# A change to a kernel

A Trainium2 kernel in Tile. Each change is traced through the code before it is run; then its result is given, and at the end why.

## The inputs

From the reference program:

~~~python
kernel_name = 'mk_adaln_d1_jaxref_r8_268de6'
~~~

The reference program's inputs, by name, type and shape:

~~~text
L0_attn_x: float32 [4, 512, 128]
L0_attn_norm_w: float32 [128]
L0_attn_in_w: float32 [512, 128]
L0_attn_in_b: float32 [512]
L0_attn_dwa_k: float32 [256, 1, 4]
L0_attn_dwa_b: float32 [256]
L0_attn_A: float32 [256, 16]
L0_attn_Bm: float32 [16, 256]
L0_attn_sym_k: float32 [256, 1, 9]
L0_attn_sym_b: float32 [256]
L0_attn_pw_w: float32 [256, 256]
L0_attn_pw_b: float32 [256]
L0_attn_ha_w: float32 [128, 256]
L0_attn_ha_b: float32 [128]
L0_attn_hb_w: float32 [128, 256]
L0_attn_hb_b: float32 [128]
L0_attn_fuse_w: float32 [256, 256]
L0_attn_fuse_b: float32 [256]
L0_attn_out_w: float32 [128, 256]
L0_attn_out_b: float32 [128]
L0_ffn_router_w: float32 [160, 128]
L0_ffn_expert_bias: float32 [160]
L0_ffn_w_gate: float32 [160, 64, 128]
L0_ffn_w_down: float32 [160, 128, 64]
L0_ffn_w_gate_shared: float32 [64, 128]
L0_ffn_w_down_shared: float32 [128, 64]
L0_c: float32 [4, 128]
L0_wmod: float32 [128, 768]
~~~

## The kernel

This version passes the check below. Parts that the changes do not touch are left out, as marked.

~~~python
from contextlib import ExitStack
import concourse.bass as bass
import concourse.tile as tile
from concourse import mybir
from concourse._compat import with_exitstack
from concourse.bass import ds, ts
from concourse.masks import make_identity
F32 = mybir.dt.float32
BF16 = mybir.dt.bfloat16
I32 = mybir.dt.int32
U32 = mybir.dt.uint32
AF = mybir.ActivationFunctionType
ALU = mybir.AluOpType
AX = mybir.AxisListType
PSUM = bass.MemoryType.PSUM
P = 128
B, L, D = 4, 512, 128
DI, DS, DC = 256, 16, 4
KS = 2 * DC + 1
PAD = KS // 2
E, INTER, TOPK = 160, 64, 8
ROUTED_SCALE = 2.5
BLK = 64
NPAIR = E // 2
NOV = 56
GP = 8
OWN = E * BLK
ROWS = OWN + NOV * P
NGO = NPAIR // GP
NCH, ECH = 4, E // 4
JCH = ECH // 2
NT = L // P
VECS = {}
MATS = {}
def _columns(table, widths):
    at = 0
# ... lines 37 to 57 left out
def adaln_block(
    ctx: ExitStack, tc: tile.TileContext, x_rows, vecs, wmod, mats, lines, w_gd, w_dsT, w_ov, out_rows
):
    nc = tc.nc
# ... lines 62 to 75 stand in the diff
    nc.sync.dma_start(vec, vecs)
    load_x(0)
    wmod_sb = moe.tile([P, 6 * D], F32, tag="yg", name="wmod_sb")
    nc.scalar.dma_start(wmod_sb, wmod)
    mat0 = moe.tile([P, NMAT - NKEEP], F32, tag="w", name="mat0", bufs=3)
    nc.sync.dma_start(mat0, mats[:, ds(NKEEP, NMAT - NKEEP)])
    mat = const.tile([P, NKEEP], F32, name="mat")
    nc.sync.dma_start(mat, mats[:, 0:NKEEP])
    line = const.tile([1, E + D], F32, name="line")
    nc.scalar.dma_start(line, lines)
# ... lines 86 to 96 stand in the diff
        tables.append(t)
        t = dram.tile([ROWS, D], F32, tag=f"result{i}", name=f"result{i}")
        results.append(t)
# ... lines 100 to 106 stand in the diff
        at = VECS[name].start + i
        return vec[:, at : at + 1]
    def m(name):
        at = MATS[name]
        if at.start < NKEEP:
            return mat[:, at]
        return mat0[:, at.start - NKEEP : at.stop - NKEEP]
    ident = const.tile([P, P], F32, name="ident")
    make_identity(nc, ident)
    ones = const.tile([1, P], F32, name="ones")
# ... lines 117 to 121 left out
    ones16 = const.tile([P, P], BF16, name="ones16")
    nc.vector.memset(ones16, 1.0)
    tri = const.tile([P, P], BF16, name="tri")
# ... lines 125 to 127 left out
    i_e = work.tile([P, E], I32, tag="k1", name="i_e")
    nc.gpsimd.iota(i_e, pattern=[[1, E]], base=0, channel_multiplier=0)
    i_q = const.tile([P, 1], I32, name="i_q")
    nc.gpsimd.iota(i_q, pattern=[[0, 1]], base=0, channel_multiplier=1)
    key_own = const.tile([P, E], F32, name="key_own")
# ... lines 133 to 136 left out
    iota_q = const.tile([P, 1], F32, name="iota_q")
    nc.vector.tensor_copy(iota_q, i_q)
    ones_e = const.tile([P, E], F32, name="ones_e")
    nc.vector.memset(ones_e, 1.0)
    vals, lows = [], []
    for i in range(2):
        t = const.tile([P, 2, L + 2 * PAD], F32, tag=f"vals{i}", name=f"vals{i}")
        nc.vector.memset(t[:, :, 0:PAD], 0.0)
        nc.vector.memset(t[:, :, PAD + L :], 0.0)
        vals.append(t)
        t = const.tile([P, L], F32, tag=f"low{i}", name=f"low{i}")
        nc.vector.memset(t[:, 0:2], 0.0)
        nc.vector.memset(t[:, L - 2 : L], 0.0)
        lows.append(t)
    short = const.tile([1, 2], I32, name="short")
    silu_c = const.tile([P, B], F32, name="silu_c")
    nc.scalar.activation(silu_c, vec[:, VECS["cT"]], AF.Silu)
# ... lines 154 to 178 stand in the diff
    ha_wT = m("ha_wT").rearrange("p (c f) -> p c f", c=2)
# ... lines 180 to 185 stand in the diff
    nc.vector.memset(taps, 0.0)
    for c in range(2):
        for k in range(DC):
            nc.vector.tensor_scalar_mul(taps[:, c, ds(32 * k, DS)], A[:, c, :], v("dwa_k", c * DC + k))
# ... lines 190 to 328 stand in the diff
                nc.tensor.matmul(pl[:, ts(i, E)], h2f[:, ts(t, P)], m("router_wT"), start=False, stop=True)
# ... lines 330 to 353 stand in the diff
            was = halves[b // 2]
            nc.vector.scalar_tensor_tensor(new, n, P - 1.0 - BLK, was["cap"], ALU.add, ALU.subtract)
        nc.vector.tensor_single_scalar(new, new, 7, ALU.logical_shift_right)
        nc.vector.tensor_tensor_scan(
            cum, ones_e, new, 0.0 if b % 2 == 0 else was["cum"][:, E - 1 : E], ALU.mult, ALU.add
        )
        nc.vector.tensor_sub(away, cum, new)
        if b % 2:
            nc.vector.tensor_sub(away, away, was["new"])
# ... lines 363 to 411 stand in the diff
                nc.vector.scalar_tensor_tensor(k1, rank, float(BLK), both(away), ALU.is_ge, ALU.mult)
            else:
                nc.vector.scalar_tensor_tensor(k1, rank, -float(BLK), both(was["cap"]), ALU.add, ALU.is_ge)
                nc.vector.tensor_mul(k1, k1, both(away))
            nc.vector.tensor_add(k1, k1, rank)
            nc.vector.tensor_add(k1, k1, both(key_at))
# ... lines 418 to 465 stand in the diff
                    out=tables[b // 2], out_offset=bass.IndirectOffsetOnAxis(ap=slot_in[:, t, k : k + 1], axis=0),
                    in_=h2[:, t, :], in_offset=None, bounds_check=ROWS - 1, oob_is_err=False,
# ... lines 468 to 475 stand in the diff
        return w
    def experts(s):
# ... lines 478 to 551 stand in the diff
                overflow_blocks(g - NGO + NOV // GP)
    def combine(b):
        slot, wk, base = ready[b]
        out_sb = work.tile([P, NT, D], F32, tag="out_sb", name=f"out_sb{b}", bufs=2)
        for t in range(NT):
            yk = moe.tile([P, TOPK, D], F32, tag="yk", name=f"yk{b}_{t}", bufs=3)
            for k in range(TOPK):
# ... lines 559 to 562 left out
            acc = out_sb[:, t, :]
            nc.vector.tensor_scalar_mul(acc, yk[:, 0, :], wk[:, t, 0:1])
            for k in range(1, TOPK):
                nc.vector.scalar_tensor_tensor(acc, yk[:, k, :], wk[:, t, k : k + 1], acc, ALU.mult, ALU.add)
            nc.vector.tensor_mul(acc, acc, gb_tok[:, b, :])
            nc.vector.tensor_add(acc, acc, base[:, t, :])
        stores.append((b, out_sb))
    stores = []
    def store():
        for b, out_sb in stores:
# ... lines 573 to 586 stand in the diff
            )
            nc.vector.tensor_reduce(tot[:, t : t + 1], top, AX.X, ALU.add)
        nc.vector.scalar_tensor_tensor(comb, comb, 0.0, prob, ALU.is_lt, ALU.mult)
        nc.vector.tensor_scalar_add(tot, tot, 1e-9)
# ... lines 591 to 625 stand in the diff
        nc.vector.tensor_mul(out_sb, pt, wide(gb_tok[:, b, :]))
        nc.vector.tensor_add(out_sb, out_sb, ready[b][2])
        nc.sync.dma_start(rows_of(out_rows, b), out_sb)
    mixer_and_router(0)
# ... lines 630 to 635 left out
    experts(0)
    combine(0)
    combine(1)
    experts(1)
    store()
    combine(2)
    combine(3)
# ... lines 643 to 658 stand in the diff
    import numpy as np
    import concourse.bacc as bacc
    from concourse.bass_utils import run_bass_kernel_spmd
    a = {k[3:].removeprefix("attn_").removeprefix("ffn_"): np.asarray(v) for k, v in inputs.items()}
    def col(v, n):
        return v.reshape(n, P, -1).transpose(1, 0, 2).reshape(P, -1)
    vec = {
        "cT": a["c"].T, "norm_w": col(a["norm_w"], 1), "in_b": col(a["in_b"], 4),
        "dwa_k": col(a["dwa_k"], 2), "dwa_b": col(a["dwa_b"], 2), "sym_k": col(a["sym_k"], 2),
        "sym_b": col(a["sym_b"], 2), "pw_b": col(a["pw_b"], 2), "ha_b": col(a["ha_b"], 1),
        "hb_b": col(a["hb_b"], 1), "fuse_b": col(a["fuse_b"], 2),
    }
    mats = {
        "in_wT": a["in_w"].T, "A": col(a["A"], 2), "BmT": col(a["Bm"].T, 2), "pw_w": col(a["pw_w"], 2),
        "ha_wT": col(a["ha_w"].T, 2), "hb_wT": col(a["hb_w"].T, 2), "fuse_wT": col(a["fuse_w"].T, 2),
        "out_wT": col(a["out_w"].T, 2), "router_wT": a["router_w"].T, "w_gsT": a["w_gate_shared"].T,
    }
# ... lines 676 to 681 stand in the diff
        "vecs": np.concatenate([vec[k] for k in VECS], axis=1),
        "wmod": a["wmod"],
        "mats": np.concatenate([mats[k] for k in MATS], axis=1),
        "lines": np.concatenate([a["expert_bias"], a["out_b"]])[None, :],
        "w_gd": w_gd.reshape(NGO, GP, P, 2 * P).transpose(0, 2, 1, 3).reshape(NGO, P, GP * 2 * P),
        "w_dsT": a["w_down_shared"].T,
        "w_ov": np.concatenate([w_d2, w_g, w_d2], axis=2),
# ... lines 689 to 691 left out
    args = [
        nc.dram_tensor(k, v.shape, mybir.dt.from_np(v.dtype), kind="ExternalInput").ap()
        for k, v in arrays.items()
    ]
    args.append(nc.dram_tensor("out", (B * L, D), F32, kind="ExternalOutput").ap())
# ... lines 697 to 700 left out
~~~

## The check

Each version is built for the chip and then run in the instruction-level simulator with its race detector on. The run must end, and the outputs must be finite and agree with the reference within bounds. A version can fail by a data race, a semaphore race, a deadlock, NaN or inf, wrong values, a read of memory that it has not written, or a refusal by the build. The simulator fills memory that was never written with NaN and refuses most reads of bytes that still belong to an earlier tile. Tile gives a tile its slot at its first write; tiles of one tag take their slots in the order in which the code first writes them, while other ready work may be reordered; a deadlock over slots is found when the kernel is built.

## Change 1, to the kernel above

~~~diff
--- before.py
+++ after.py
@@ -62,14 +62,21 @@
     const = ctx.enter_context(tc.tile_pool(name="const", bufs=1))
     work = ctx.enter_context(tc.tile_pool(name="work", bufs=2))
     moe = ctx.enter_context(tc.tile_pool(name="moe", bufs=2))
-    ps_a = ctx.enter_context(tc.tile_pool(name="ps_a", bufs=3, space=PSUM))
-    ps_e = ctx.enter_context(tc.tile_pool(name="ps_e", bufs=5, space=PSUM))
+    ps_m = [ctx.enter_context(tc.tile_pool(name=f"ps_m{i}", bufs=2, space=PSUM)) for i in range(2)]
+    ps_x = ctx.enter_context(tc.tile_pool(name="ps_x", bufs=1, space=PSUM))
+    ps_y = ctx.enter_context(tc.tile_pool(name="ps_y", bufs=2, space=PSUM))
     dram = ctx.enter_context(tc.tile_pool(name="dram", bufs=1, space=bass.MemoryType.DRAM))
     def rows_of(t, b):
         return t[ds(b * L, L), :].rearrange("(t p) f -> p t f", t=NT)
     x_sb = []
+    def bank(i, name):
+        return ps_m[i % 2].tile([P, 512], F32, tag="a", name=name)
+    def tiles(ap):
+        return ap.rearrange("p (t f) -> p t f", t=NT)
+    def own(b, shape, dtype, tag, name):
+        return work.tile(shape, dtype, tag=f"{tag}{b % 2}", name=f"{name}_{b}", bufs=1)
     def load_x(b):
-        t = work.tile([P, NT, D], F32, tag="x", name=f"x{b}")
+        t = own(b, [P, NT, D], F32, "x", "x")
         nc.sync.dma_start(t, rows_of(x_rows, b))
         x_sb.append(t)
     vec = const.tile([P, NVEC], F32, name="vec")
@@ -86,11 +93,8 @@
     wds = const.tile([INTER, D], F32, name="wds")
     nc.scalar.dma_start(wds, w_dsT)
     load_x(1)
-    hz = []
-    for i in range(3):
-        t = const.tile([P, 4, P], F32, tag=f"hz{i}", name=f"hz{i}")
-        nc.vector.memset(t, 0.0)
-        hz.append(t)
+    zero = const.tile([P, 4 * D], F32, name="zero")
+    nc.vector.memset(zero, 0.0)
     tables, results = [], []
     for i in range(2):
         t = dram.tile([ROWS, D], F32, tag=f"table{i}", name=f"table{i}")
@@ -100,7 +104,7 @@
     def clear(i):
         nc.sync.dma_start(
             tables[i].rearrange("(p i r) f -> p i (r f)", p=P, r=4),
-            hz[i].rearrange("p c r -> p (c r)").unsqueeze(1).to_broadcast([P, ROWS // P // 4, 4 * D]),
+            zero.unsqueeze(1).to_broadcast([P, ROWS // P // 4, 4 * D]),
         )
     clear(0)
     def v(name, i=0):
@@ -154,25 +158,30 @@
     silu_t = const.tile([P, B, P], F32, name="silu_t")
     nc.vector.tensor_copy(silu_t, silu_c.unsqueeze(2).to_broadcast([P, B, P]))
     gb_tok = const.tile([P, B, D], F32, name="gb_tok")
-    mods = []
     def modulation(b):
-        mod = work.tile([P, 6, D], F32, tag="mod", name=f"mod{b}")
+        mod = own(b, [P, 6, D], F32, "mod", "mod")
         for i in range(2):
-            pm = ps_a.tile([P, 512], F32, tag="a", name=f"pm{b}_{i}")
-            nc.tensor.matmul(pm[:, 0 : 3 * D], silu_t[:, b, :], wmod_all[:, ds(i * 3 * D, 3 * D)], start=True, stop=True)
+            pm = bank(b, f"pm{b}_{i}")
+            nc.tensor.matmul(pm[:, 0 : 3 * D], silu_t[:, b, :], wmod_sb[:, ds(i * 3 * D, 3 * D)], start=True, stop=True)
             nc.scalar.copy(mod[:, ds(3 * i, 3), :].rearrange("p k f -> p (k f)"), pm[:, 0 : 3 * D])
-        halves = mod.rearrange("p (h k) f -> p h k f", h=2)
-        nc.vector.tensor_scalar_add(halves[:, :, 1, :], halves[:, :, 1, :], 1.0)
-        g = halves[:, :, 2, :]
-        sign = work.tile([P, 2, D], F32, tag="u", name=f"sign{b}")
+        parts = mod.rearrange("p (h k) f -> p h k f", h=2)
+        nc.vector.tensor_scalar_add(parts[:, :, 1, :], parts[:, :, 1, :], 1.0)
+        g = parts[:, :, 2, :]
+        sign = own(b, [P, 2, D], F32, "fm", "sign")
         nc.vector.tensor_scalar(sign, g, 0.0, 2.0, ALU.is_ge, ALU.mult)
-        size = work.tile([P, 2, D], F32, tag="u", name=f"size{b}")
+        size = own(b, [P, 2, D], F32, "prob", "size")
         nc.vector.scalar_tensor_tensor(size, g, -1.0, g, ALU.mult, ALU.max)
         nc.vector.tensor_scalar_max(size, size, 0.25)
         nc.vector.scalar_tensor_tensor(g, sign, -1.0, size, ALU.add, ALU.mult)
         nc.vector.tensor_copy(gb_tok[:, b, :], mod[:, 5, :])
         return mod
-    wmod_all = wmod_sb
+    mods = [modulation(b) for b in range(2)]
+    pm = bank(1, "pm_f")
+    for i in range(2):
+        nc.tensor.matmul(pm[:, ds(i * B, B)], wmod_sb[:, ds((3 + i) * D, D)], silu_c, start=True, stop=True)
+    mod_f = const.tile([P, 2 * B], F32, name="mod_f")
+    nc.vector.tensor_copy(mod_f, pm[:, 0 : 2 * B])
+    nc.vector.tensor_scalar_add(mod_f[:, B:], mod_f[:, B:], 1.0)
     BmT = m("BmT").rearrange("p (c s) -> p c s", c=2)
     A = m("A").rearrange("p (c s) -> p c s", c=2)
     pw_w = m("pw_w").rearrange("p (c d) -> p c d", c=2)
@@ -180,6 +189,10 @@
     hb_wT = m("hb_wT").rearrange("p (c f) -> p c f", c=2)
     fuse_wT = m("fuse_wT").rearrange("p (c o) -> p c o", c=2)
     out_wT = m("out_wT").rearrange("p (c o) -> p c o", c=2)
+    pf = bank(1, "pf0")
+    nc.tensor.matmul(pf[:, 0:D], ones, line[:, E : E + D], start=True, stop=True)
+    out_bt = const.tile([P, D], F32, name="out_bt")
+    nc.vector.tensor_copy(out_bt, pf[:, 0:D])
     in_wn = const.tile([P, 2 * DI], F32, name="in_wn")
     nc.vector.tensor_scalar_mul(in_wn, m("in_wT"), v("norm_w"))
     taps = const.tile([P, 2, P], F32, name="taps")
@@ -190,139 +203,148 @@
     dia = const.tile([P, KS, P], F32, name="dia")
     for k in range(KS):
         nc.vector.tensor_scalar_mul(dia[:, k, :], ident, v("sym_k", k))
-    pf = ps_a.tile([P, 512], F32, tag="a", name="pf")
+    pf = bank(1, "pf")
     for c in range(2):
         nc.tensor.matmul(pf[:, 0:DS], ha_wT[:, c, :], BmT[:, c, :], start=(c == 0), stop=(c == 1))
     g1 = work.tile([P, DC, 32], F32, tag="g1", name="g1", bufs=1)
     nc.vector.memset(g1, 0.0)
     nc.vector.tensor_copy(g1[:, :, 0:DS], pf[:, 0:DS].unsqueeze(1).to_broadcast([P, DC, DS]))
-    pf = ps_a.tile([P, 512], F32, tag="a", name="pf2")
+    pf = bank(1, "pf2")
     for c in range(2):
         nc.tensor.matmul(pf[:, 0:DI], hb_wT[:, c, :], pw_w[:, c, :], start=(c == 0), stop=(c == 1))
     hpw = work.tile([P, DI], F32, tag="hpw", name="hpw", bufs=1)
     nc.vector.tensor_copy(hpw, pf[:, 0:DI])
-    pf = ps_a.tile([P, 512], F32, tag="a", name="pf3")
+    pf = bank(1, "pf3")
     for c in range(2):
         nc.tensor.matmul(pf[:, 0:1], hb_wT[:, c, :], v("pw_b", c), start=(c == 0), stop=(c == 1))
     bias_b = const.tile([P, 1], F32, name="bias_b")
     nc.vector.tensor_add(bias_b, pf[:, 0:1], v("hb_b"))
-    pf = ps_a.tile([P, 512], F32, tag="a", name="pf4")
+    pf = bank(1, "pf4")
     nc.tensor.matmul(pf[:, 0:DI], g1.rearrange("p k s -> p (k s)"), fuse_wT[:, 0, :], start=True, stop=True)
     w_low = const.tile([P, DI], F32, name="w_low")
     nc.vector.tensor_copy(w_low, pf[:, 0:DI])
     w_sym = const.tile([P, 2, DI], F32, name="w_sym")
     for c in range(2):
-        pf = ps_a.tile([P, 512], F32, tag="a", name=f"pf5_{c}")
+        pf = bank(1, f"pf5_{c}")
         nc.tensor.matmul(pf[:, 0:DI], hpw[:, ts(c, P)], fuse_wT[:, 1, :], start=True, stop=True)
         nc.vector.tensor_copy(w_sym[:, c, :], pf[:, 0:DI])
-    pf = ps_a.tile([P, 512], F32, tag="a", name="pf7")
+    pf = bank(1, "pf7")
     for c in range(2):
         nc.tensor.matmul(pf[0:DS, 0:1], A[:, c, :], v("dwa_b", c), start=(c == 0), stop=(c == 1))
     bias_l = const.tile([DS, 1], F32, name="bias_l")
     nc.vector.tensor_copy(bias_l, pf[0:DS, 0:1])
     bias_y = const.tile([P, 2], F32, name="bias_y")
     for c in range(2):
-        pf = ps_a.tile([P, 512], F32, tag="a", name=f"pf6_{c}")
+        pf = bank(1, f"pf6_{c}")
         nc.tensor.matmul(pf[:, 0:1], fuse_wT[:, 0, ts(c, P)], v("ha_b"), start=True, stop=False)
         nc.tensor.matmul(pf[:, 0:1], w_low[0:DS, ts(c, P)], bias_l, start=False, stop=False)
         nc.tensor.matmul(pf[:, 0:1], fuse_wT[:, 1, ts(c, P)], bias_b, start=False, stop=True)
         nc.vector.tensor_add(bias_y[:, c : c + 1], pf[:, 0:1], v("fuse_b", c))
     def wide(ap):
         return ap.unsqueeze(1).to_broadcast([P, NT, D])
-    def modulated_norm(x, scale, shift, name):
-        st = work.tile([P, NT, 6], F32, tag="st", name=f"st_{name}")
-        mv = work.tile([P, NT, 2], F32, tag="mv", name=f"mv_{name}")
+    def normed(b, x, name):
+        st = own(b, [P, NT, 6], F32, "st", f"st_{name}")
+        mv = own(b, [P, NT, 2], F32, "mv", f"mv_{name}")
         for t in range(NT):
             nc.vector.bn_stats(st[:, t, :], x[:, t, :])
             nc.vector.bn_aggr(mv[:, t, :], st[:, t, :])
-        rs = work.tile([P, NT], F32, tag="rs", name=f"rs_{name}")
+        rs = own(b, [P, NT], F32, "rs", f"rs_{name}")
         nc.scalar.activation(rs, mv[:, :, 1], AF.Sqrt, bias=eps_ln)
         nc.vector.reciprocal(rs, rs)
-        off = work.tile([P, NT], F32, tag="off", name=f"off_{name}")
+        off = own(b, [P, NT], F32, "off", f"off_{name}")
         nc.vector.scalar_tensor_tensor(off, mv[:, :, 0], -1.0, rs, ALU.mult, ALU.mult)
-        h = work.tile([P, NT, D], F32, tag="u", name=f"u_{name}")
+        u = own(b, [P, NT, D], F32, "u", f"u_{name}")
         for t in range(NT):
             nc.scalar.activation(
-                h[:, t, :], x[:, t, :], AF.Identity, bias=off[:, t : t + 1], scale=rs[:, t : t + 1]
+                u[:, t, :], x[:, t, :], AF.Identity, bias=off[:, t : t + 1], scale=rs[:, t : t + 1]
             )
-        nc.vector.tensor_mul(h, h, wide(scale))
-        out = work.tile([P, NT, D], F32, tag=f"out_{name[0]}", name=f"out_{name}")
-        nc.vector.tensor_add(out, h, wide(shift))
-        return out
-    def feature_major(x, name):
-        px = ps_a.tile([P, 512], F32, tag="a", name=f"px_{name}")
-        for t in range(NT):
-            nc.tensor.transpose(px[:, ts(t, P)], x[:, t, :], ident)
-        out = work.tile([P, L], F32, tag="fm", name=f"fm_{name}")
-        nc.scalar.copy(out, px)
-        return out
+        return u
     ready, halves, keep = {}, {}, {}
     def mixer_and_router(b):
         x = x_sb[b]
-        mod = modulation(b)
-        h = modulated_norm(x, mod[:, 1, :], mod[:, 0, :], f"a{b}")
-        ssq = work.tile([P, NT], F32, tag="ssq", name=f"ssq{b}")
-        hn = work.tile([P, NT, D], F32, tag="u", name=f"hn{b}")
+        mod = mods[b] if b < 2 else modulation(b)
+        u = normed(b, x, "a")
+        h = own(b, [P, NT, D], F32, "h", "h")
+        nc.vector.tensor_mul(u, u, wide(mod[:, 1, :]))
+        nc.vector.tensor_add(h, u, wide(mod[:, 0, :]))
+        ssq = own(b, [P, NT], F32, "ssq", "ssq")
+        hn = own(b, [P, NT, D], F32, "u", "hn")
         for t in range(NT):
             nc.scalar.activation(hn[:, t, :], h[:, t, :], AF.Square, accum_out=ssq[:, t : t + 1])
-        rr = work.tile([P, NT], F32, tag="rs", name=f"rr{b}")
+        rr = own(b, [P, NT], F32, "rs", "rr")
         nc.scalar.activation(rr, ssq, AF.Sqrt, bias=eps_rms, scale=1.0 / D)
         nc.vector.reciprocal(rr, rr)
+        px = bank(b, f"px_h{b}")
         for t in range(NT):
             nc.scalar.activation(hn[:, t, :], h[:, t, :], AF.Copy, scale=rr[:, t : t + 1])
-        hf = feature_major(hn, f"h{b}")
+            nc.tensor.transpose(px[:, ts(t, P)], hn[:, t, :], ident)
+        hf = own(b, [P, L], F32, "fm", "hf")
+        nc.scalar.copy(hf, px)
+        val, low = vals[b % 2], lows[b % 2]
+        def project(o):
+            ph = bank(b, f"ph{b}_{o}")
+            nc.tensor.matmul(ph, in_wn[:, ts(o, P)], hf, start=True, stop=True)
+            return ph
+        for c in range(2):
+            nc.scalar.activation(val[:, c, PAD : PAD + L], project(2 + c), AF.Identity, bias=v("in_b", 2 + c))
+        out_bg = own(b, [P, D], F32, "out_bg", "out_bg")
+        nc.vector.tensor_mul(out_bg, out_bt, mod[:, 2, :])
         nc.vector.tensor_mul(h, h, wide(mod[:, 2, :]))
-        nc.vector.tensor_add(h, h, x)
-        out_wg = work.tile([P, 2, D], F32, tag="out_wg", name=f"out_wg{b}")
+        out_wg = own(b, [P, 2, D], F32, "out_wg", "out_wg")
         nc.vector.tensor_mul(out_wg, out_wT, mod[:, 2, :].unsqueeze(1).to_broadcast([P, 2, D]))
-        out_bg = work.tile([1, D], F32, tag="out_bg", name=f"out_bg{b}")
-        nc.vector.tensor_mul(out_bg, line[:, E : E + D], mod[0:1, 2, :])
-        val, low = vals[b % 2], lows[b % 2]
-        gate = work.tile([P, 2, L], F32, tag="gate", name=f"gate{b}")
-        for o in (2, 3, 0, 1):
-            ph = ps_a.tile([P, 512], F32, tag="a", name=f"ph{b}_{o}")
-            nc.tensor.matmul(ph, in_wn[:, ts(o, P)], hf, start=True, stop=True)
-            if o < 2:
-                nc.scalar.activation(gate[:, o, :], ph, AF.Sigmoid, bias=v("in_b", o))
-            else:
-                nc.scalar.activation(val[:, o - 2, PAD : PAD + L], ph, AF.Identity, bias=v("in_b", o))
-        s = work.tile([P, 2, L], F32, tag="s", name=f"s{b}")
-        pc = ps_a.tile([P, 512], F32, tag="a", name=f"pc{b}")
-        for k in range(KS):
-            nc.tensor.matmul(pc, dia[:, k, :], val[:, 0, k : k + L], start=(k == 0), stop=(k == KS - 1))
-        nc.vector.tensor_scalar(s[:, 1, :], val[:, 1, 0:L], v("sym_k", KS), v("sym_b", 1), ALU.mult, ALU.add)
-        for k in range(1, KS):
-            nc.vector.scalar_tensor_tensor(
-                s[:, 1, :], val[:, 1, k : k + L], v("sym_k", KS + k), s[:, 1, :], ALU.mult, ALU.add
+        s = own(b, [P, 2, L], F32, "s", "s")
+        def conv(c):
+            nc.vector.tensor_scalar(
+                s[:, c, :], val[:, c, 0:L], v("sym_k", c * KS), v("sym_b", c), ALU.mult, ALU.add
             )
-        pu = ps_a.tile([P, 512], F32, tag="a", name=f"pu{b}")
+            for k in range(1, KS):
+                nc.vector.scalar_tensor_tensor(
+                    s[:, c, :], val[:, c, k : k + L], v("sym_k", c * KS + k), s[:, c, :], ALU.mult, ALU.add
+                )
+            nc.scalar.activation(s[:, c, :], s[:, c, :], AF.Silu)
+        pu = bank(b, f"pu{b}")
         for c in range(2):
             nc.tensor.matmul(pu, taps[:, c, :], val[:, c, PAD : PAD + L], start=(c == 0), stop=(c == 1))
         for k in range(DC):
             at, to, n = ds(32 * k, 32), max(0, 1 - k), L - abs(k - 1)
             nc.scalar.copy(low[at, to : to + n], pu[at, to + k - 1 : to + k - 1 + n])
-        nc.scalar.activation(s[:, 0, :], pc, AF.Silu, bias=v("sym_b", 0))
-        nc.scalar.activation(s[:, 1, :], s[:, 1, :], AF.Silu)
+        gate = own(b, [P, 2, L], F32, "gate", "gate")
+        if b < 2:
+            pc = bank(b, f"pc{b}")
+            for k in range(KS):
+                nc.tensor.matmul(pc, dia[:, k, :], val[:, 0, k : k + L], start=(k == 0), stop=(k == KS - 1))
+        conv(1)
         for o in range(2):
-            py = ps_a.tile([P, 512], F32, tag="a", name=f"py{b}_{o}")
+            nc.scalar.activation(gate[:, o, :], project(o), AF.Sigmoid, bias=v("in_b", o))
+        if b < 2:
+            nc.scalar.activation(s[:, 0, :], pc, AF.Silu, bias=v("sym_b", 0))
+        else:
+            conv(0)
+        nc.vector.tensor_add(h, h, x)
+        nc.vector.tensor_add(h, h, wide(out_bg))
+        for o in range(2):
+            py = bank(b, f"py{b}_{o}")
             nc.tensor.matmul(py, w_low[:, ts(o, P)], low, start=True, stop=False)
-            for c in range(2):
-                nc.tensor.matmul(py, w_sym[:, c, ts(o, P)], s[:, c, :], start=False, stop=(c == 1))
+            for c in (1, 0):
+                nc.tensor.matmul(py, w_sym[:, c, ts(o, P)], s[:, c, :], start=False, stop=(c == 0))
             nc.vector.scalar_tensor_tensor(
                 gate[:, o, :], py, bias_y[:, o : o + 1], gate[:, o, :], ALU.add, ALU.mult
             )
-        po = ps_a.tile([P, NT, D], F32, tag="a", name=f"po{b}")
-        for t in range(NT):
-            nc.tensor.matmul(po[:, t, :], ones, out_bg, start=True, stop=False)
+        po = tiles(bank(b, f"po{b}"))
+        for t in range(NT):
             for c in range(2):
-                nc.tensor.matmul(po[:, t, :], gate[:, c, ts(t, P)], out_wg[:, c, :], start=False, stop=(c == 1))
+                nc.tensor.matmul(po[:, t, :], gate[:, c, ts(t, P)], out_wg[:, c, :], start=(c == 0), stop=(c == 1))
         x1 = work.tile([P, NT, D], F32, tag="base", name=f"x1_{b}", bufs=B)
         nc.vector.tensor_add(x1, po, h)
-        h2 = modulated_norm(x1, mod[:, 4, :], mod[:, 3, :], f"f{b}")
-        h2f = feature_major(h2, f"g{b}")
-        prob = work.tile([P, NT, E], F32, tag="prob", name=f"prob{b}")
+        u = normed(b, x1, "f")
+        px = bank(b, f"px_g{b}")
+        for t in range(NT):
+            nc.tensor.transpose(px[:, ts(t, P)], u[:, t, :], ident)
+        h2f = own(b, [P, L], F32, "fm", "h2f")
+        nc.scalar.activation(h2f, px, AF.Identity, bias=mod_f[:, b : b + 1], scale=mod_f[:, B + b : B + b + 1])
+        prob = own(b, [P, NT, E], F32, "prob", "prob")
         for half in range(2):
-            pl = ps_a.tile([P, 512], F32, tag="a", name=f"pl{b}_{half}")
+            pl = bank(b, f"pl{b}_{half}")
             for i in range(2):
                 t = 2 * half + i
                 nc.tensor.matmul(pl[:, ts(i, E)], ones, line[:, 0:E], start=True, stop=False)
@@ -330,24 +352,27 @@
             nc.scalar.activation(
                 prob[:, ds(2 * half, 2), :], pl[:, 0 : 2 * E].rearrange("p (i e) -> p i e", i=2), AF.Sigmoid
             )
-        top = work.tile([P, NT, TOPK], F32, tag="top", name=f"top{b}")
-        idx = work.tile([P, NT, TOPK], U32, tag="idx", name=f"idx{b}")
-        repl = work.tile([P, NT, E], F32, tag="repl", name=f"repl{b}", bufs=1)
-        for t in range(NT):
-            nc.vector.max(out=top[:, t, :], in_=prob[:, t, :])
-            nc.vector.match_replace(
-                out=repl[:, t, :], in_to_replace=top[:, t, :], in_values=prob[:, t, :], imm_value=-1.0
-            )
-            nc.vector.max_index(out=idx[:, t, :], in_max=top[:, t, :], in_values=prob[:, t, :])
-        chosen = work.tile([P, NT, E], BF16, tag="chosen", name=f"chosen{b}", bufs=1)
-        nc.vector.tensor_scalar(chosen, repl, 0.0, None, ALU.is_lt)
-        pn = ps_a.tile([P, 512], F32, tag="a", name=f"pn{b}")
+        top = own(b, [P, NT, TOPK], F32, "top", "top")
+        repl = own(b, [P, NT, E], F32, "repl", "repl")
+        chosen = own(b, [P, NT, E], BF16, "chosen", "chosen")
+        for half in range(2):
+            for t in (2 * half, 2 * half + 1):
+                nc.vector.max(out=top[:, t, :], in_=prob[:, t, :])
+                nc.vector.match_replace(
+                    out=repl[:, t, :], in_to_replace=top[:, t, :], in_values=prob[:, t, :], imm_value=-1.0
+                )
+            at = ds(2 * half, 2)
+            nc.vector.tensor_scalar(chosen[:, at, :], repl[:, at, :], 0.0, None, ALU.is_lt)
+        h2 = own(b, [P, NT, D], F32, "h2", "h2")
+        nc.vector.tensor_mul(u, u, wide(mod[:, 4, :]))
+        nc.vector.tensor_add(h2, u, wide(mod[:, 3, :]))
+        pn = bank(b, f"pn{b}")
         for t in range(NT):
             nc.tensor.matmul(pn[:, 0:E], ones16, chosen[:, t, :], start=(t == 0), stop=(t == NT - 1))
         n = pn[:, 0:E]
-        new = work.tile([P, E], I32, tag="new", name=f"new{b}")
-        cum = work.tile([P, E], F32, tag=f"cum{b % 2}", name=f"cum{b}")
-        away = work.tile([P, E], F32, tag=f"away{b % 2}", name=f"away{b}")
+        new = own(b, [P, E], I32, "new", "new")
+        cum = own(b, [P, E], F32, "cum", "cum")
+        away = own(b, [P, E], F32, "away", "away")
         if b % 2 == 0:
             nc.vector.tensor_single_scalar(new, n, P - 1.0 - BLK, ALU.add)
         else:
@@ -363,49 +388,19 @@
         nc.vector.scalar_tensor_tensor(away, away, float(P), far, ALU.mult, ALU.add)
         if b % 2:
             nc.vector.tensor_sub(away, away, was["moved"])
-        if b % 2 == 0:
-            newf = work.tile([P, E], F32, tag="newf", name=f"newf{b}")
-            nc.vector.tensor_copy(newf, new)
-            moved = work.tile([P, E], F32, tag="moved", name=f"moved{b}")
-            nc.vector.scalar_tensor_tensor(moved, newf, 1.0, away, ALU.is_ge, ALU.mult)
-            cap = work.tile([P, E], F32, tag="cap", name=f"cap{b}")
-            nc.vector.scalar_tensor_tensor(cap, newf, float(P), n, ALU.mult, ALU.subtract)
-            key1 = work.tile([P, E], F32, tag="key1", name=f"key1_{b}")
-            nc.vector.tensor_add(key1, key_own, moved)
-            nc.vector.tensor_add(key1, key1, n)
-            halves[b // 2] = {"cap": cap, "cum": cum, "new": newf, "moved": moved, "key": key1}
-            key_at = key_own
-        else:
-            key_at = was["key"]
-            junk = work.tile([NOV, E], F32, tag="junk", name=f"junk{b}")
-            eo = work.tile([NOV, 2], F32, tag="eo", name=f"eo{b}")
-            for i, c in enumerate((was["cum"], cum)):
-                nc.vector.scalar_tensor_tensor(
-                    junk, c[0:NOV, :], iota_q[0:NOV], ones_e[0:NOV, :], ALU.is_le, ALU.mult,
-                    accum_out=eo[:, i : i + 1],
-                )
-            nc.vector.scalar_tensor_tensor(eo[:, 0:1], eo[:, 0:1], float(E), eo[:, 0:1], ALU.is_lt, ALU.mult)
-            nc.vector.tensor_add(eo[:, 0:1], eo[:, 0:1], eo[:, 1:2])
-            peo = ps_a.tile([P, 512], F32, tag="a", name=f"peo{b}")
-            nc.tensor.matmul(peo[0:1, 0:NOV], eo[:, 0:1], ident[0:NOV, 0:NOV], start=True, stop=True)
-            eo_row = work.tile([1, NOV], I32, tag="eo_row", name=f"eo_row{b}", bufs=2)
-            nc.vector.tensor_scalar_min(eo_row, peo[0:1, 0:NOV], float(E - 1))
-            nc.vector.tensor_single_scalar(
-                short[:, b // 2 : b // 2 + 1], cum[0:1, E - 1 : E], float(NOV), ALU.is_gt
-            )
-            halves[b // 2]["eo_row"] = eo_row
-        keys = work.tile([P, NT, TOPK], F32, tag="keys", name=f"keys{b}")
+        key_at = key_own if b % 2 == 0 else was["key"]
+        keys = own(b, [P, NT, TOPK], F32, "keys", "keys")
         for half in range(2):
-            pr = ps_a.tile([P, 512], F32, tag="a", name=f"pr{b}_{half}")
+            pr = bank(b, f"pr{b}_{half}")
             for i in range(2):
                 t = 2 * half + i
-                for u in range(t + 1):
+                for q in range(t + 1):
                     nc.tensor.matmul(
-                        pr[:, ts(i, E)], tri if u == t else ones16, chosen[:, u, :],
-                        start=(u == 0), stop=(u == t),
+                        pr[:, ts(i, E)], tri if q == t else ones16, chosen[:, q, :],
+                        start=(q == 0), stop=(q == t),
                     )
             rank = pr[:, 0 : 2 * E].rearrange("p (i e) -> p i e", i=2)
-            k1 = work.tile([P, 2, E], F32, tag="k1", name=f"k1_{b}_{half}")
+            k1 = own(b, [P, 2, E], F32, f"k1_{half}", f"k1_{half}")
             def both(ap):
                 return ap.unsqueeze(1).to_broadcast([P, 2, E])
             if b % 2 == 0:
@@ -418,48 +413,10 @@
             nc.vector.scalar_tensor_tensor(k1, repl[:, ds(2 * half, 2), :], 0.0, k1, ALU.is_lt, ALU.mult)
             for i in range(2):
                 nc.vector.max(out=keys[:, 2 * half + i, :], in_=k1[:, i, :])
-        ikey = work.tile([P, NT, TOPK], I32, tag="ikey", name=f"ikey{b}", bufs=1)
+        ikey = own(b, [P, NT, TOPK], I32, "ikey", "ikey")
         nc.vector.tensor_copy(ikey, keys)
-        slot_in = work.tile([P, NT, TOPK], U32, tag="slot_in", name=f"slot_in{b}", bufs=2)
+        slot_in = own(b, [P, NT, TOPK], U32, "slot_in", "slot_in")
         nc.vector.tensor_single_scalar(slot_in, ikey.bitcast(U32), 0xFFFF, ALU.bitwise_and)
-        slot_out = work.tile([P, NT, TOPK], U32, tag="slot_out", name=f"slot_out{b}", bufs=B)
-        nc.vector.tensor_scalar_min(slot_out, slot_in, ROWS - 1.0)
-        low3 = work.tile([P, NT, TOPK], U32, tag="low3", name=f"low3_{b}", bufs=1)
-        nc.vector.tensor_scalar(low3, slot_out, 7, 7, ALU.bitwise_and, ALU.logical_shift_left)
-        up3 = work.tile([P, NT, TOPK], U32, tag="up3", name=f"up3_{b}", bufs=1)
-        nc.vector.tensor_scalar(up3, slot_out, 7, 7, ALU.logical_shift_right, ALU.bitwise_and)
-        nc.vector.tensor_tensor(low3, low3, up3, ALU.bitwise_or)
-        nc.vector.tensor_single_scalar(slot_out, slot_out, 0xFFFF - 0x387, ALU.bitwise_and)
-        nc.vector.tensor_tensor(slot_out, slot_out, low3, ALU.bitwise_or)
-        ek = work.tile([P, NT, TOPK], I32, tag="ek", name=f"ek{b}", bufs=1)
-        nc.vector.tensor_single_scalar(ek, ikey, 16, ALU.logical_shift_right)
-        hit = work.tile([P, NT, TOPK, TOPK], F32, tag="u", name=f"hit{b}")
-        def square(ap, axis):
-            return ap.unsqueeze(axis).to_broadcast([P, NT, TOPK, TOPK])
-        nc.vector.tensor_tensor(hit, square(ek, 3), square(idx, 2), ALU.is_equal)
-        nc.vector.tensor_mul(hit, hit, square(top, 2))
-        wk = work.tile([P, NT, TOPK], F32, tag="wk", name=f"wk{b}", bufs=B)
-        nc.vector.tensor_reduce(wk, hit, AX.X, ALU.add)
-        tot = work.tile([P, NT], F32, tag="tot", name=f"tot{b}")
-        nc.vector.tensor_reduce(tot, top, AX.X, ALU.add)
-        nc.vector.tensor_scalar_add(tot, tot, 1e-9)
-        nc.vector.reciprocal(tot, tot)
-        nc.vector.tensor_scalar_mul(tot, tot, ROUTED_SCALE)
-        nc.vector.tensor_mul(wk, wk, tot.unsqueeze(2).to_broadcast([P, NT, TOPK]))
-        ph = ps_a.tile([P, 512], F32, tag="a", name=f"phs{b}")
-        nc.tensor.matmul(ph[0:INTER, :], m("w_gsT"), h2f, start=True, stop=True)
-        hs = work.tile([INTER, L], F32, tag="u", name=f"hss{b}")
-        nc.scalar.activation(hs, ph[0:INTER, :], AF.Silu)
-        pt = ps_a.tile([P, NT, D], F32, tag="a", name=f"psh{b}")
-        for t in range(NT):
-            nc.tensor.matmul(pt[:, t, :], hs[:, ts(t, P)], wds, start=True, stop=True)
-        shared = work.tile([P, NT, D], F32, tag="u", name=f"shared{b}")
-        nc.vector.tensor_mul(shared, pt, wide(gb_tok[:, b, :]))
-        nc.vector.tensor_add(x1, x1, shared)
-        for name, t in (("h2", h2f), ("prob", prob)):
-            kept = dram.tile(list(t.shape), F32, tag=f"{name}_kept{b}", name=f"{name}_kept{b}")
-            nc.scalar.dma_start(kept, t)
-            keep[name, b] = kept
         for t in range(NT):
             for k in range(TOPK):
                 ins = nc.gpsimd.indirect_dma_start(
@@ -468,8 +425,77 @@
                 ).ins
                 tc.declare_no_dep(ins, group=f"dispatch{b // 2}", reason="different rows")
                 tc.add_to_no_dep_group(f"dispatch{b // 2}", ins)
-        ready[b] = (slot_out, wk, x1)
-    nhz = 0
+        if b % 2 == 0:
+            newf = own(b, [P, E], F32, "newf", "newf")
+            nc.vector.tensor_copy(newf, new)
+            moved = own(b, [P, E], F32, "moved", "moved")
+            nc.vector.scalar_tensor_tensor(moved, newf, 1.0, away, ALU.is_ge, ALU.mult)
+            cap = own(b, [P, E], F32, "cap", "cap")
+            nc.vector.scalar_tensor_tensor(cap, newf, float(P), n, ALU.mult, ALU.subtract)
+            key1 = own(b, [P, E], F32, "key1", "key1")
+            nc.vector.tensor_add(key1, key_own, moved)
+            nc.vector.tensor_add(key1, key1, n)
+            halves[b // 2] = {"cap": cap, "cum": cum, "new": newf, "moved": moved, "key": key1}
+        else:
+            junk = own(b, [NOV, E], F32, "junk", "junk")
+            eo = own(b, [NOV, 2], F32, "eo", "eo")
+            for i, c in enumerate((was["cum"], cum)):
+                nc.vector.scalar_tensor_tensor(
+                    junk, c[0:NOV, :], iota_q[0:NOV], ones_e[0:NOV, :], ALU.is_le, ALU.mult,
+                    accum_out=eo[:, i : i + 1],
+                )
+            nc.vector.scalar_tensor_tensor(eo[:, 0:1], eo[:, 0:1], float(E), eo[:, 0:1], ALU.is_lt, ALU.mult)
+            nc.vector.tensor_add(eo[:, 0:1], eo[:, 0:1], eo[:, 1:2])
+            peo = bank(b, f"peo{b}")
+            nc.tensor.matmul(peo[0:1, 0:NOV], eo[:, 0:1], ident[0:NOV, 0:NOV], start=True, stop=True)
+            eo_row = work.tile([1, NOV], I32, tag="eo_row", name=f"eo_row{b}", bufs=2)
+            nc.vector.tensor_scalar_min(eo_row, peo[0:1, 0:NOV], float(E - 1))
+            nc.vector.tensor_single_scalar(
+                short[:, b // 2 : b // 2 + 1], cum[0:1, E - 1 : E], float(NOV), ALU.is_gt
+            )
+            halves[b // 2]["eo_row"] = eo_row
+        row = work.tile([P, NT, TOPK], U32, tag="row", name=f"row{b}", bufs=B)
+        nc.vector.tensor_scalar_min(row, slot_in, ROWS - 1.0)
+        bits = own(b, [P, 3, NT, TOPK], U32, "bits", "bits")
+        nc.vector.tensor_scalar(bits[:, 0], row, 7, 7, ALU.logical_shift_right, ALU.bitwise_and)
+        nc.vector.tensor_scalar(bits[:, 1], row, 7, 6, ALU.bitwise_and, ALU.logical_shift_left)
+        nc.vector.tensor_scalar(bits[:, 2], row, 0x40, 3, ALU.bitwise_and, ALU.logical_shift_left)
+        nc.vector.tensor_single_scalar(row, row, 0xFC38, ALU.bitwise_and)
+        for i in range(3):
+            nc.vector.tensor_tensor(row, row, bits[:, i], ALU.bitwise_or)
+        ek = own(b, [P, NT, TOPK], I32, "ek", "ek")
+        nc.vector.tensor_single_scalar(ek, ikey, 16, ALU.logical_shift_right)
+        idx = own(b, [P, NT, TOPK], U32, "idx", "idx")
+        for t in range(NT):
+            nc.vector.max_index(out=idx[:, t, :], in_max=top[:, t, :], in_values=prob[:, t, :])
+        hit = own(b, [P, NT, TOPK, TOPK], F32, "u", "hit")
+        def square(ap, axis):
+            return ap.unsqueeze(axis).to_broadcast([P, NT, TOPK, TOPK])
+        nc.vector.tensor_tensor(hit, square(ek, 3), square(idx, 2), ALU.is_equal)
+        nc.vector.tensor_mul(hit, hit, square(top, 2))
+        wk = work.tile([P, NT, TOPK], F32, tag="wk", name=f"wk{b}", bufs=B)
+        nc.vector.tensor_reduce(wk, hit, AX.X, ALU.add)
+        tot = own(b, [P, NT], F32, "tot", "tot")
+        nc.vector.tensor_reduce(tot, top, AX.X, ALU.add)
+        nc.vector.tensor_scalar_add(tot, tot, 1e-9)
+        nc.vector.reciprocal(tot, tot)
+        nc.vector.tensor_scalar_mul(tot, tot, ROUTED_SCALE)
+        nc.vector.tensor_mul(wk, wk, tot.unsqueeze(2).to_broadcast([P, NT, TOPK]))
+        ph = bank(b, f"phs{b}")
+        nc.tensor.matmul(ph[0:INTER, :], m("w_gsT"), h2f, start=True, stop=True)
+        hs = own(b, [INTER, L], F32, "u", "hs")
+        nc.scalar.activation(hs, ph[0:INTER, :], AF.Silu)
+        pt = tiles(bank(b, f"psh{b}"))
+        for t in range(NT):
+            nc.tensor.matmul(pt[:, t, :], hs[:, ts(t, P)], wds, start=True, stop=True)
+        shared = own(b, [P, NT, D], F32, "h", "shared")
+        nc.vector.tensor_mul(shared, pt, wide(gb_tok[:, b, :]))
+        nc.vector.tensor_add(x1, x1, shared)
+        for name, t in (("h2", h2f), ("prob", prob)):
+            kept = dram.tile(list(t.shape), F32, tag=f"{name}_kept{b}", name=f"{name}_kept{b}")
+            nc.scalar.dma_start(kept, t)
+            keep[name, b] = kept
+        ready[b] = (row, wk, x1)
     def weights(g, name):
         w = moe.tile([P, GP, 2, P], F32, tag="w", name=f"w{name}", bufs=3)
         nc.sync.dma_start(w, w_gd[g, :, :].rearrange("p (j k i) -> p j k i", j=GP, k=2))
@@ -478,74 +504,71 @@
         table, result, eo_row = tables[s], results[s], halves[s]["eo_row"]
         def rows(t, g):
             return t[ds(g * GP * P, GP * P), :].rearrange("(p j) f -> p j f", j=GP)
-        def transposed(g):
+        def turned(g):
             xg = moe.tile([P, GP, D], F32, tag="xg", name=f"xg{s}_{g}")
             nc.sync.dma_start(xg, rows(table, g))
             xs = moe.tile([P, GP, P], F32, tag="xs", name=f"xs{s}_{g}")
             for half in range(2):
-                px = ps_e.tile([P, 4, P], F32, tag="e", name=f"px{s}_{g}_{half}")
+                px = ps_x.tile([P, 4, P], F32, tag="x", name=f"px{s}_{g}_{half}")
                 for c in range(4):
                     nc.tensor.transpose(px[:, c, :], xg[:, 4 * half + c, :], ident)
                 nc.vector.tensor_copy(xs[:, ds(4 * half, 4), :], px)
             return xs
-        def store_rows(g, yg):
+        def store_rows(g, at, py):
+            yg = moe.tile([P, GP, D], F32, tag="yg", name=f"yg{s}_{g}")
+            nc.scalar.copy(at(yg, 0), py[0])
+            nc.vector.tensor_copy(at(yg, 1), py[1])
             nc.scalar.dma_start(rows(result, g), yg)
         def own_blocks(g):
-            nonlocal nhz
             w = weights(g, f"{s}_{g}")
-            xs = transposed(g)
-            yg = moe.tile([P, GP, D], F32, tag="yg", name=f"yg{s}_{g}")
-            for half in range(2):
-                name = f"{s}_{g}_{half}"
-                ph = ps_e.tile([P, 4, P], F32, tag="e", name=f"ph{name}")
-                py = ps_e.tile([P, 4, D], F32, tag="e", name=f"py{name}")
-                h = hz[nhz % len(hz)]
-                nhz += 1
-                for c in range(4):
-                    j = half * 4 + c
-                    nc.tensor.matmul(ph[:, c, :], w[:, j, 0, :], xs[:, :, ts(j, 16)], start=True, stop=True)
+            xs = turned(g)
+            ph = ps_x.tile([P, GP, BLK], F32, tag="h", name=f"ph{s}_{g}")
+            for j in range(GP):
                 for r in range(2):
-                    at = ds(r * INTER, INTER)
-                    nc.scalar.activation(
-                        h[at, :, :].rearrange("p c (i r k) -> p (c i) r k", r=2, k=8)[:, :, r, :],
-                        ph[at, :, :].rearrange("p c (i r k) -> p (c i) r k", r=2, k=8)[:, :, r, :],
-                        AF.Silu,
+                    nc.tensor.matmul(
+                        ph[ds((r ^ (j & 1)) * INTER, INTER), j, :], w[:, j, 0, ds(r * INTER, INTER)],
+                        xs[:, :, ds(16 * j + 8 * r, 8)], start=True, stop=True,
                     )
-                for c in range(4):
-                    nc.tensor.matmul(py[:, c, :], h[:, c, :], w[:, half * 4 + c, 1, :], start=True, stop=True)
-                nc.scalar.copy(yg[:, ds(half * 4, 4), :], py)
-            store_rows(g, yg)
+            h = moe.tile([P, GP, BLK], F32, tag="ho", name=f"h{s}_{g}")
+            nc.scalar.activation(h, ph, AF.Silu)
+            py = [ps_y.tile([P, 4, D], F32, tag="y", name=f"py{s}_{g}_{k}") for k in range(2)]
+            for j in range(GP):
+                for r in range(2):
+                    at = ds((r ^ (j & 1)) * INTER, INTER)
+                    nc.tensor.matmul(
+                        py[j & 1][ds(r * BLK, BLK), j // 2, :], h[at, j, :], w[at, j, 1, :], start=True, stop=True
+                    )
+            store_rows(g, lambda t, k: t[:, k::2, :], py)
         def overflow_blocks(g):
             ow = moe.tile([P, 4, 2, D + INTER], F32, tag="ow", name=f"ow{s}_{g}", bufs=3)
             with tc.manual_schedule(engines={mybir.EngineType.SP}):
-                for c in range(4):
-                    for r in range(2):
-                        q = g * GP + 4 * r + c
-                        e = nc.sync.value_load(eo_row[0:1, q : q + 1], min_val=0, max_val=E - 1)
-                        nc.sync.dma_start(
-                            ow[:, c, r, :],
-                            w_ov[ds(e, 1), :, ds(r * D, D + INTER)].rearrange("e p k -> p (e k)"),
-                        )
+                _, es = nc.values_load_multi_w_load_instructions(
+                    eo_row[0:1, ts(g, GP)], engines=(mybir.EngineType.SP,), min_val=0, max_val=E - 1,
+                    skip_runtime_bounds_check_because="a count of experts, at most E - 1 by a min",
+                )
+                for q in range(GP):
+                    r, c = q // 4, q % 4
+                    nc.sync.dma_start(
+                        ow[:, c, r, :],
+                        w_ov[ds(es[q], 1), :, ds(r * D, D + INTER)].rearrange("e p k -> p (e k)"),
+                    )
             g += NGO
-            xs = transposed(g)
-            yg = moe.tile([P, GP, D], F32, tag="yg", name=f"yg{s}_{g}")
-            ph = ps_e.tile([P, 4, P], F32, tag="e", name=f"ph{s}_{g}")
+            xs = turned(g)
+            ph = ps_x.tile([P, 4, P], F32, tag="h", name=f"ph{s}_{g}")
             for c in range(4):
                 for r in range(2):
                     nc.tensor.matmul(
                         ph[ds(r * INTER, INTER), c, :], ow[:, c, r, ds((1 - r) * D, INTER)],
-                        xs[:, :, ts(4 * r + c, 16)], start=True, stop=True,
+                        xs[:, :, ts(4 * r + c, 16)].rearrange("f i (k q) -> f k i q", k=2), start=True, stop=True,
                     )
-            h = moe.tile([P, 4, P], F32, tag="ho", name=f"ho{s}_{g}", bufs=1)
+            h = moe.tile([P, 4, P], F32, tag="ho", name=f"h{s}_{g}")
             nc.scalar.activation(h, ph, AF.Silu)
-            py = [ps_e.tile([P, 4, D], F32, tag="e", name=f"py{s}_{g}_{r}") for r in range(2)]
+            py = [ps_y.tile([P, 4, D], F32, tag="y", name=f"py{s}_{g}_{r}") for r in range(2)]
             for c in range(4):
                 for r in range(2):
                     at = ds(r * INTER, INTER)
                     nc.tensor.matmul(py[r][:, c, :], h[at, c, :], ow[at, c, r, ds(r * INTER, D)], start=True, stop=True)
-            for r in range(2):
-                nc.scalar.copy(yg[:, ds(4 * r, 4), :], py[r])
-            store_rows(g, yg)
+            store_rows(g, lambda t, r: t[:, ds(4 * r, 4), :], py)
         for g in range(NGO):
             own_blocks(g)
             if g >= NGO - NOV // GP:
@@ -573,14 +596,14 @@
             nc.sync.dma_start(rows_of(out_rows, b), out_sb)
         stores.clear()
     def dense(b):
-        h2f = work.tile([P, L], F32, tag="fm", name=f"h2_d{b}")
-        prob = work.tile([P, NT, E], F32, tag="prob", name=f"prob_d{b}")
+        h2f = own(0, [P, L], F32, "fm", f"h2_d{b}")
+        prob = own(0, [P, NT, E], F32, "prob", f"prob_d{b}")
         for name, t in (("h2", h2f), ("prob", prob)):
             nc.sync.dma_start(t, keep[name, b])
-        comb = work.tile([P, NT, E], F32, tag="repl", name=f"comb_d{b}", bufs=1)
-        tot = work.tile([P, NT], F32, tag="tot", name=f"tot_d{b}")
-        for t in range(NT):
-            top = work.tile([P, TOPK], F32, tag="top", name=f"top_d{b}_{t}")
+        comb = own(0, [P, NT, E], F32, "repl", f"comb_d{b}")
+        tot = own(0, [P, NT], F32, "tot", f"tot_d{b}")
+        for t in range(NT):
+            top = own(0, [P, TOPK], F32, "top", f"top_d{b}_{t}")
             nc.vector.max(out=top, in_=prob[:, t, :])
             nc.vector.match_replace(
                 out=comb[:, t, :], in_to_replace=top, in_values=prob[:, t, :], imm_value=-1.0
@@ -591,35 +614,37 @@
         nc.vector.reciprocal(tot, tot)
         nc.vector.tensor_scalar_mul(tot, tot, ROUTED_SCALE)
         nc.vector.tensor_mul(comb, comb, tot.unsqueeze(2).to_broadcast([P, NT, E]))
-        parts = work.tile([P, NT, NCH, 3, ECH], BF16, tag="s", name=f"parts_d{b}")
+        parts = own(0, [P, NT, NCH, 3, ECH], BF16, "s", f"parts_d{b}")
         comb4 = comb.rearrange("p t (c e) -> p t c e", c=NCH)
         for part in range(3):
             nc.vector.tensor_copy(parts[:, :, :, part, :], comb4)
             if part < 2:
                 nc.vector.tensor_sub(comb4, comb4, parts[:, :, :, part, :])
-        combT = work.tile([3 * ECH, NCH, L], BF16, tag="gate", name=f"combT_d{b}")
+        combT = own(0, [3 * ECH, NCH, L], BF16, "gate", f"combT_d{b}")
         for c in range(NCH):
-            pt = ps_a.tile([P, L], BF16, tag="a", name=f"pt_d{b}_{c}")
+            pt = ps_m[0].tile([P, L], BF16, tag="a", name=f"pt_d{b}_{c}")
             for t in range(NT):
                 nc.tensor.transpose(
                     pt[0 : 3 * ECH, ts(t, P)], parts[:, t, c, :, :].rearrange("p k e -> p (k e)"), ident16
                 )
             nc.vector.tensor_copy(combT[:, c, :], pt[0 : 3 * ECH, :])
-        acc = ps_a.tile([P, 512], F32, tag="a", name=f"acc_d{b}")
+        acc = ps_x.tile([P, 512], F32, tag="x", name=f"acc_d{b}")
         for j in range(NPAIR):
             if j % GP == 0:
                 w = weights(j // GP, f"d{b}_{j}")
-            ph = ps_e.tile([P, 512], F32, tag="e", name=f"ph_d{b}_{j}")
-            nc.tensor.matmul(ph, w[:, j % GP, 0, :], h2f, start=True, stop=True)
-            pb = ps_e.tile([P, 512], F32, tag="e", name=f"pb_d{b}_{j}")
+            ph = bank(1, f"ph_d{b}_{j}")
+            for r in range(2):
+                at = ds((r ^ (j & 1)) * INTER, INTER)
+                nc.tensor.matmul(ph[at, :], w[:, j % GP, 0, ds(r * INTER, INTER)], h2f, start=True, stop=True)
+            pb = ps_y.tile([P, 512], F32, tag="y", name=f"pb_d{b}_{j}")
             nc.tensor.matmul(pb, sel[:, j % JCH, :], combT[:, j // JCH, :], start=True, stop=True)
             hs = moe.tile([P, L], F32, tag="xs", name=f"hs_d{b}_{j}")
             nc.scalar.activation(hs, ph, AF.Silu)
             nc.vector.tensor_mul(hs, hs, pb)
             nc.tensor.matmul(acc, w[:, j % GP, 1, :], hs, start=(j == 0), stop=(j == NPAIR - 1))
-        res = work.tile([P, L], F32, tag="fm", name=f"res_d{b}")
+        res = own(0, [P, L], F32, "u", f"res_d{b}")
         nc.vector.tensor_copy(res, acc)
-        pt = ps_a.tile([P, NT, D], F32, tag="a", name=f"pr_d{b}")
+        pt = tiles(bank(0, f"pr_d{b}"))
         for t in range(NT):
             nc.tensor.transpose(pt[:, t, :], res[:, ts(t, P)], ident)
         out_sb = work.tile([P, NT, D], F32, tag="out_sb", name=f"out_d{b}", bufs=2)
@@ -643,16 +668,18 @@
     store()
     flags = [nc.values_load(short[0:1, s : s + 1], min_val=0, max_val=1) for s in range(2)]
     with tc.If(flags[0] + flags[1] > 0):
-        ident16 = work.tile([P, P], BF16, tag="u", name="ident16")
+        ident16 = own(1, [P, P], BF16, "u", "ident16")
         nc.vector.tensor_copy(ident16, ident)
         sel = moe.tile([3 * ECH, JCH, P], BF16, tag="ow", name="sel", bufs=3)
         nc.gpsimd.memset(sel, 0.0)
-        sel4 = sel.rearrange("p j (e r) -> p j e r", e=2)
+        sel4 = sel.rearrange("p (j k) (e r) -> p j k e r", k=2, e=2)
         for part in range(3):
-            nc.gpsimd.affine_select(
-                out=sel4, in_=sel4, compare_op=ALU.not_equal, fill=1.0, base=-part * ECH,
-                pattern=[[-2, JCH], [-1, 2], [0, INTER]], channel_multiplier=1,
-            )
+            for odd in range(2):
+                at = sel4[:, :, odd, :, :]
+                nc.gpsimd.affine_select(
+                    out=at, in_=at, compare_op=ALU.not_equal, fill=1.0, base=-part * ECH - 3 * odd,
+                    pattern=[[-4, JCH // 2], [1 if odd else -1, 2], [0, INTER]], channel_multiplier=1,
+                )
         for b in range(B):
             dense(b)
 def kernel(**inputs):
@@ -676,6 +703,7 @@
     w_g, w_d = a["w_gate"].transpose(0, 2, 1), a["w_down"].transpose(0, 2, 1)
     w_gd = np.stack([w_g.reshape(NPAIR, 2, D, INTER).transpose(0, 2, 1, 3).reshape(NPAIR, P, P),
                      w_d.reshape(NPAIR, P, D)], axis=2)
+    w_gd[1::2, :, 1, :] = w_gd[1::2, :, 1, :].reshape(-1, 2, INTER, D)[:, ::-1].reshape(-1, P, D)
     w_d2 = np.tile(w_d, (1, 2, 1))
     arrays = {
         "x": a["x"].reshape(B * L, D),
~~~

### Trace

1. Hunks in order.
- Pools: `ps_a` (3) and `ps_e` (5) give way to `ps_m0`, `ps_m1` (tag `a`, 2 each), `ps_x` (bufs 1, tags `x`, `h`) and `ps_y` (tag `y`, 2). `own` gives one slot per tag and parity of `b`.
- `hz` is replaced by `zero`, the source of `clear`.
- `modulation(0)` and `(1)` move up; new `mod_f` and `out_bt`; set-up matmuls use `bank(1)`.
- Mixer: `normed`, `conv`, bias through `out_bg`, `h2f` from `px` with `mod_f`, `h2` built later, `max_index` moved.
- The parity blocks, `row`, `wk` and the shared expert move behind the scatter; new bit map in `row`.
- `own_blocks`: half-width matmuls, `py[j & 1]`, `store_rows`.
- `overflow_blocks`: one multi-load, rearranged `xs`.
- `dense`, `sel` and the host swap of `w_gd[1::2, :, 1, :]`.

2. PSUM count: 2 + 2 + 2 (tags `x`, `h`) + 2 = 8 banks. `ph` of `[P, 8, 64]` fp32 is 2 KiB, one bank. It fits.

3. Does tag `a` with two slots form a cycle? Parity `b`, in order: `px_h`, `ph_2`, `ph_3`, `pu`, `pc`, `ph_0`, `ph_1`. `pc` stays until the Silu, written after both sigmoids. With `pc` held, `ph_0` can take the slot of `pu`, freed by the `low` copies; `ph_1` can take that of `ph_0`, freed by its sigmoid. Later `pn` is held until `cap` and `key1` (even `b`). `pr_0` and `pr_1` take the other slot in turn; the `k1` reads of `pr_0` need `away`, which needs only `pn`. For odd `b`, `pn` is last read by `new`. No holder waits on a tile that needs its slot.

4. SBUF tags with one slot. Tag `u`: `u_a` is last read by `tensor_add(h, u, ...)`, before `hn`. `hn` ends with the transposes; `u_f` ends with `tensor_add(h2, u, ...)`; `hit`, then `hs`. Tag `h`: `h` ends at `tensor_add(x1, po, h)`, then `shared`. Tag `fm`: `sign`, `hf` (last read by `project(1)`), `h2f`. Tag `rs`: `rs_a`, `rr`, `rs_f` follow each other. `cum0` of `b = 0` is read by `b = 1` as `was["cum"]`, and `b = 2` writes it afterwards. Every chain runs forward.

5. `wmod_sb` has tag `yg` in `moe` (2 slots). `modulation(2)` and `(3)` still read it inside `mixer_and_router`. The order of calls in lines 630 to 635 is left out; with one slot held, `yg` still turns over through the other.

6. `mod_f`: output `[f, b]` is the sum over `k` of `wmod[k, (3 + i) * D + f] * silu_c[k, b]`. `i = 0` is shift (`mod[:, 3]`), columns 0..3; `i = 1` is scale, columns 4..7, plus 1. The activation takes `bias=mod_f[:, b]`, `scale=mod_f[:, B + b]`, matching `h2`. The transposes read `u` before `tensor_mul(u, u, ...)` overwrites it, and Tile tracks that. The two `start=True` matmuls are single groups: the Trainium skill, "PSUM — Partial Sum Buffer", states that the flag clears bits, not data, so columns 0..3 survive.

7. Bias and conv. `out_bt` is `out_b` on every partition; `h = h * g + x + out_b * g`, the former sum. In `po`, each `t` is a closed group of two matmuls. `conv(0)` uses `sym_k` 0..8 and `sym_b` 0, as `dia` and the Silu bias did. In `py`, `start` is on `w_low`, `stop` on `c == 0`, the last. `low` columns 0 (k = 0) and 510, 511 come from the kept memsets.

8. Moved blocks. `away` is complete before `k1`; `key_at` for odd `b` comes from `halves`, set in the even call. `idx` is written before `hit`; `prob` is not altered. `chosen` halves 0 and 1 cover `t` 0..3. `h2` is written before the scatter reads it.

9. Own rows. Local table row is `8p + i`, `xs[f, i, p]`. Rows of pair `j`, expert `r` are `128j + 64r + m`, so `p = 16j + 8r + (m >> 3)`, `i = m & 7`: this is `ds(16 * j + 8 * r, 8)`. The streamed column is `q = 8i + (m >> 3)`, 64 wide. The result sits at partition `64r + q`, slot `j` (`k::2` index `j // 2` is slot `j`), local row `512r + 64i + 8(m >> 3) + j`. In `row`: bits 7..9 (`j`) go to 0..2, bits 0..2 go to 6..8, bit 6 goes to 9, and `0xFC38` keeps 3..5 and 10..15. For `j = 3, r = 1, m = 13`: table row 461, result 512 + 320 + 8 + 3 = 843; the bits give 3 + 320 + 512 + 8 = 843.

10. Halves. `ph` for `(j, r)` lands at half `r ^ (j & 1)`; both halves are written for each `j`, so the Silu reads only written PSUM. The host swap puts expert `r` of an odd pair at half `r ^ 1`; `GP` is even, so parities agree. `h[at]` and `w[at]` start on the same partition.

11. Overflow rows. Block `q`, `p = 16q + 8k + u`; the order `(k i q)` gives column `64k + 8i + u`, row `512k + 64i + 8u + q`, where table bit 6 is `k`. The same map holds. In `py[r]` all writes come from row half `r`: one row tile per bank. `es[q]` replaces the single loads; whether the builder takes eight registers is not shown by the printed lines.

12. Row tiles in `own_blocks`. Run `j = 0`: `r = 0` reads `at` = partitions 0..63 and writes `py[0][0:64, 0]`; `r = 1` reads 64..127 and writes `py[0][64:128, 0]`. Two row tiles write one bank back to back. `j = 1` does so crosswise in `py[1]`; `j = 2, r = 0` reads 0..63 again. With `py[j & 1]`, partitions 0..63 of `py[0]` are always written from rows 0..63, and 64..127 from rows 64..127; `py[1]` is the reverse. So no quadrant sees two row tiles. The Trainium skill, "PSUM — Partial Sum Buffer", measures the collision for row tiles on one bank and quadrant, yet also quotes the vendor that different row tiles cannot share a bank at once. Tile gives two TensorE writes queue order only. Does the check go by bank or by quadrant? The printed lines do not settle it. With `r ^ (j & 1)` as index each bank would hold one row tile; the code indexes by `j & 1`, and its XOR serves another end: consecutive writes `(j, 1)` and `(j + 1, 0)` share a row tile, `(j, 0)` and `(j, 1)` do not and share a bank. By quadrant it is clean; by bank it conflicts on the first group.

13. `store_rows`: ScalarE reads `py[0]`, VectorE reads `py[1]`, different banks; together they fill `yg` before the DMA.

14. `dense`: `sel` for `j = 2jj + odd`. Even: partition = base + `4jj + e`. Odd: `p - 3 - 4jj + e = 0`, so half 0 gets `4jj + 3` (expert `r = 1`), matching `ph[at]`. `acc` holds tag `x` alone; `res` uses tag `u0`, `ident16` `u1`.

15. SBUF: parity tags equal the former two slots; growth is `repl` (2.5 KiB), `chosen`, `k1`, `h2`, `ho`, `bits`, against 4 KiB freed from `hz`. The total cannot be formed from the printed lines.

16. Weighing. Indices, banks and slot chains close. The riskiest new access is the pair of writes into `py[j & 1]` from two row tiles. `ds(r * BLK, BLK)` with `at` fixed per half keeps each quadrant to one row tile, which meets the measured rule but not the stricter by-bank wording. The forecast is a pass; a bank conflict is the next most likely outcome, then a refusal for space.

Verdict before the run: it passes the check (chance of passing: 57 in 100).

### Result

The version passed the check.

## Why change 1 passed

A near version failed with a data race:

~~~text
PsumBankConflict: PSUM bank conflict (core 0): PE WRITE(py0_0_0_1781) and the earlier PE WRITE(py0_0_0_1781) both use PSUM bank 6, partitions 0-31, and nothing orders them: the earlier instruction is PE instruction #276 and engine PE is only synchronized with PE instructions through #259. PSUM collision: two Tensor Engine matmuls from different row tiles (stationary operands at SBUF partitions 0 and 64, tiling mode 64x64) write the same PSUM bank quadrant (partitions 0-63 and 0-63) without ordering. The PE array runs different row tiles of one tiling mode concurrently; on trn2 this is NRT error 1004 (PSUM_COLLISION) at 4 or more fp32 columns per matmul and silently wrong sums at 1-2 columns. [cut]
~~~

From that version to this one (the hunks that bear on the fault; 2 others are left out):

~~~diff
--- before.py
+++ after.py
@@ -534,14 +532,12 @@
             h = moe.tile([P, GP, BLK], F32, tag="ho", name=f"h{s}_{g}")
             nc.scalar.activation(h, ph, AF.Silu)
-            for half in range(2):
-                py = ps_y.tile([P, 4, D], F32, tag="y", name=f"py{s}_{g}_{half}")
-                for c in range(4):
-                    j = half * 4 + c
-                    for r in range(2):
-                        at = ds((r ^ (j & 1)) * INTER, INTER)
-                        nc.tensor.matmul(
-                            py[ds(r * BLK, BLK), c, :], h[at, j, :], w[at, j, 1, :], start=True, stop=True
-                        )
-                store_rows(g, half, py)
+            py = [ps_y.tile([P, 4, D], F32, tag="y", name=f"py{s}_{g}_{k}") for k in range(2)]
+            for j in range(GP):
+                for r in range(2):
+                    at = ds((r ^ (j & 1)) * INTER, INTER)
+                    nc.tensor.matmul(
+                        py[j & 1][ds(r * BLK, BLK), j // 2, :], h[at, j, :], w[at, j, 1, :], start=True, stop=True
+                    )
+            store_rows(g, lambda t, k: t[:, k::2, :], py)
         def overflow_blocks(g):
             ow = moe.tile([P, 4, 2, D + INTER], F32, tag="ow", name=f"ow{s}_{g}", bufs=3)
~~~

The weakest place is the down-projection in `own_blocks`, where the operands `h[at, j, :]` and `w[at, j, 1, :]` start at partition `(r ^ (j & 1)) * INTER`, so two row tiles alternate. The deciding rule comes from the message: unordered matmuls of different row tiles of one tiling mode must not write the same bank quadrant. The Trainium skill, "PSUM — Partial Sum Buffer", measures the same for bank and quadrant, but it also quotes the vendor's wider wording, by whole bank. The two differ, and the checker names the quadrant.

In the near version `py[ds(r * BLK, BLK), c, :]` put `j` = 0..3 into one bank. Partitions 0..63 (`r = 0`) were written from rows 0..63 for `j = 0` and from rows 64..127 for `j = 1`. That matches "stationary operands at SBUF partitions 0 and 64" and "partitions 0-63 and 0-63" in `py0_0_0_1781`; this is likely the pair, since the message gives only #276.

The same `at` stands in the passing kernel. `py[j & 1][ds(r * BLK, BLK), j // 2, :]` protects it: with `j & 1` fixed per bank, each partition half always receives one row tile. Two row tiles still share a bank on different quadrants; on a chip that is not run.

The trace in hindsight. Step 12 decided it: "no quadrant sees two row tiles". The pass settles its open question for the checker: it goes by quadrant. Step 15 is false in its growth list: "`k1`, `h2`" for `h2`, since `h2` takes two slots as the removed tag `out_f` did, growth 0; it also omits `out_bt` (0.5 KiB) and `mod_f`. Its "parity tags equal the former two slots" is false too: `cum` and `away` had two tags of two slots, four in all, and now have two; `ikey` and `ek` had one slot and now have two; `newf`, `moved`, `cap`, `key1`, `junk` and `eo` are written at one parity only and fall from two slots to one. Step 5 rested on left-out lines, and steps 11 and 15 left the eight-register load and the SBUF total open; the build accepted both. Nothing printed shows that the branch with `dense` (step 14) ran.

To carry over. When matmuls are cut to 64 contraction rows, list for each PSUM tile and output partition range the start partitions of the stationary operands that write it. Two different starts in one tiling mode on one bank quadrant with only queue order between them collide.
